# A change to a kernel

A Trainium2 kernel in Tile for eight cores. Each change is traced through the code before it is run; then its result is given, and at the end why.

## The inputs

From the reference program:

~~~python
kernel_name = 'mk_seq_postln_d1_jaxref_r2_72dee5'
_drawn_inputs = setup_float32
def setup_float32(seed: int=0):
    np.random.seed(seed)
    _w = jnp.asarray
    def _L0_attn_setup():
        import jax, jax.numpy as jnp
        import numpy as np
        D_MODEL = 512
        NUM_HEADS = 16
        B, S = (1, 2048)
        key = jax.random.key(0)
        kx, kq, kk, kv, ko = jax.random.split(key, 5)
        std = (1.0 / D_MODEL) ** 0.5
        def trunc(k):
            return std * jax.random.truncated_normal(k, -3.0, 3.0, (D_MODEL, D_MODEL), dtype=jnp.float32)
        return {'x': jax.random.normal(kx, (B, S, D_MODEL), dtype=jnp.float32), 'W_Q': trunc(kq), 'W_K': trunc(kk), 'W_V': trunc(kv), 'W_O': trunc(ko)}
    _L0_attn_in = _L0_attn_setup()
    def _L0_ffn_setup():
        import jax, jax.numpy as jnp
        import numpy as np
        B, S, D, E = (2, 1024, 512, 8)
        key = jax.random.key(0)
        ks = jax.random.split(key, 5)
        x = jax.random.normal(ks[0], (B, S, D), dtype=jnp.float32)
        router_w = jax.random.normal(ks[1], (E, D), dtype=jnp.float32) * 0.02
        router_b = jnp.zeros((E,), dtype=jnp.float32)
        expert_w = jax.random.normal(ks[2], (E, D, D), dtype=jnp.float32) * 0.02
        expert_b = jnp.zeros((E, D), dtype=jnp.float32)
        return {'x': x, 'router_w': router_w, 'router_b': router_b, 'expert_w': expert_w, 'expert_b': expert_b}
    _L0_ffn_in = _L0_ffn_setup()
    _d = {'L0_attn_x': _L0_attn_in['x'], 'L0_attn_W_Q': _L0_attn_in['W_Q'], 'L0_attn_W_K': _L0_attn_in['W_K'], 'L0_attn_W_V': _L0_attn_in['W_V'], 'L0_attn_W_O': _L0_attn_in['W_O'], 'L0_ffn_router_w': _L0_ffn_in['router_w'], 'L0_ffn_router_b': _L0_ffn_in['router_b'], 'L0_ffn_expert_w': _L0_ffn_in['expert_w'], 'L0_ffn_expert_b': _L0_ffn_in['expert_b']}
    _x0 = _d['L0_attn_x']
    _d['L0_attn_x'] = jax.random.normal(jax.random.fold_in(jax.random.key(0), 1), (8, 1024, 512), dtype=_x0.dtype)
    del _x0
    return _d
def setup_float32(seed=0):
    import zlib
    import numpy as np
    out = dict(_drawn_inputs(seed))
    spreads = {'L0_ffn_router_b': (0.0, 0.1), 'L0_ffn_expert_b': (0.0, 0.347)}
    factors = {}
    for name, (base, spread) in spreads.items():
        noise = np.random.default_rng([zlib.crc32(name.encode()), seed]).standard_normal(out[name].shape)
        drawn = base * np.exp(spread * noise) if base else spread * noise
        out[name] = jnp.asarray(drawn.astype(out[name].dtype))
    for name, factor in factors.items():
        out[name] = (out[name] * factor).astype(out[name].dtype)
    return out
def setup_inputs():
    return {k: jnp.asarray(v).astype(jnp.bfloat16) for k, v in setup_float32(0).items()}
~~~

## The kernel

This version passes the check below.

~~~python
from collections import deque
from contextlib import ExitStack
from concourse import mybir
import concourse.bass as bass
ALL = ("core_a", "core_b", "hbm")
def input_shard_spec():
    return {
        "L0_attn_x": (ALL, None, None),
        "L0_ffn_expert_w": (ALL, None, None),
    }
GROUPS = [(0, 1, 2, 3), (4, 5)]
GOF = {t: g for g, ts in enumerate(GROUPS) for t in ts}
NGS = [len(ts) + 7 for ts in GROUPS]
NG = max(NGS)
PER = [2.4, 1.4, 1.5, 1.4, 1.4]
BLOCKS = [(0, 256), (256, 256), (512, 256), (768, 128), (896, 128)]
def kernel(tc, ins, outs):
    nc = tc.nc
    bf = mybir.dt.bfloat16
    f32 = mybir.dt.float32
    ACT = mybir.ActivationFunctionType
    ALU = mybir.AluOpType
    AX = mybir.AxisListType
    out = outs[0]
    x = ins["L0_attn_x"].rearrange("b s d -> (b s) d")
    W = [ins["L0_attn_W_" + c] for c in "QKVO"]
    rw, rb = ins["L0_ffn_router_w"], ins["L0_ffn_router_b"]
    ew, eb = ins["L0_ffn_expert_w"], ins["L0_ffn_expert_b"]
    NT = 8
    groups = [list(range(8))]
    with ExitStack() as st:
        cst = st.enter_context(tc.sbuf_pool(name="cst", bufs=1))
        wk = st.enter_context(tc.sbuf_pool(name="wk", bufs=2))
        xgp = st.enter_context(tc.sbuf_pool(name="xgp", bufs=1))
        pp = st.enter_context(tc.sbuf_pool(name="pp", bufs=3))
        ps_s = st.enter_context(tc.psum_pool(name="ps_s", bufs=5))
        ps_m = st.enter_context(tc.psum_pool(name="ps_m", bufs=3))
        dr = st.enter_context(tc.tile_pool(name="dr", bufs=1, space=bass.MemoryType.DRAM))
        ident = cst.tile([128, 128], bf, name="ident")
        ones = cst.tile([128, 128], bf, name="ones")
        desc = cst.tile([128, 8], f32, name="desc")
        mhalf = cst.tile([128, 1], f32, name="mhalf")
        i32 = mybir.dt.int32
        trii = cst.tile([128, 128], bf, name="trii")
        tri = cst.tile([128, 128], bf, name="tri")
        thr = cst.tile([128, 8, 4], f32, name="thr")
        low = cst.tile([128, 8, 8], f32, name="low")
        tix = cst.tile([128, NG, 8], f32, name="tix")
        ohall = cst.tile([128, NT, 8], bf, name="ohall")
        wall = cst.tile([128, NT], f32, name="wall")
        ohpad = cst.tile([128, 2, 128], bf, name="ohpad")
        ebp = cst.tile([128, 512], bf, name="ebp")
        rbb = cst.tile([128, 8], bf, name="rbb")
        xn = cst.tile([128, NT, 512], bf, name="xn")
        wn = cst.tile([128, 4, 4, 512], bf, name="wn")
        en = cst.tile([128, 4, 512], bf, name="en")
        xv = x.rearrange("(t p) d -> p t d", p=128)
        def wv(i):
            return W[i].rearrange("(t p) d -> p t d", p=128)
        nc.sync.dma_start(out=xn[:, 0:2], in_=xv[:, 0:2])
        nc.scalar.dma_start(out=wn[:, 0], in_=wv(0))
        nc.sync.dma_start(out=wn[:, 1], in_=wv(1))
        nc.scalar.dma_start(out=wn[:, 2], in_=wv(2))
        nc.sync.dma_start(out=xn[:, 2:NT], in_=xv[:, 2:NT])
        nc.sync.dma_start(out=wn[:, 3], in_=wv(3))
        nc.sync.dma_start(out=en[:], in_=ew[0].rearrange("(t p) d -> p t d", p=128))
        rwn = cst.tile([8, 512], bf, name="rwn")
        nc.sync.dma_start(out=rwn[:], in_=rw[:, :])
        nc.vector.memset(ebp[:], 0.0)
        nc.sync.dma_start(out=ebp[0:8, :], in_=eb[:, :])
        nc.sync.dma_start(out=rbb[:], in_=rb[:].unsqueeze(0).to_broadcast([128, 8]))
        zer = cst.tile([128, 512], bf, name="zer")
        nc.vector.memset(zer[:], 0.0)
        nc.vector.memset(ones[:], 1.0)
        nc.vector.memset(mhalf[:], -0.5)
        nc.gpsimd.affine_select(out=ident[:], in_=ones[:], pattern=[[-1, 128]], compare_op=ALU.is_equal, fill=0.0, base=0, channel_multiplier=1)
        nc.vector.memset(ohpad[:], 0.0)
        nc.gpsimd.affine_select(out=tri[:], in_=ones[:], pattern=[[1, 128]], compare_op=ALU.is_gt, fill=0.0, base=0, channel_multiplier=-1)
        nc.gpsimd.affine_select(out=trii[:], in_=ones[:], pattern=[[1, 128]], compare_op=ALU.is_ge, fill=0.0, base=0, channel_multiplier=-1)
        nc.vector.memset(low[:], 1.0)
        nc.gpsimd.affine_select(out=low[:], in_=low[:], pattern=[[1, 8], [-1, 8]], compare_op=ALU.is_gt, fill=0.0, base=0, channel_multiplier=0)
        nc.gpsimd.iota(thr[:], pattern=[[0, 8], [128, 4]], base=0, channel_multiplier=0, allow_small_or_imprecise_dtypes=True)
        nc.gpsimd.iota(tix[:], pattern=[[1, NG], [0, 8]], base=0, channel_multiplier=0, allow_small_or_imprecise_dtypes=True)
        nc.gpsimd.iota(desc[:], pattern=[[-1, 8]], base=8, channel_multiplier=0, allow_small_or_imprecise_dtypes=True)
        xT = cst.tile([128, 4, 1024], bf, name="xT")
        wT = cst.tile([128, 4, 4, 512], bf, name="wT")
        eT = cst.tile([128, 4, 512], bf, name="eT")
        eTall = cst.tile([128, 8, 2048], bf, name="eTall")
        rwT = cst.tile([128, 4, 8], bf, name="rwT")
        QK = cst.tile([128, 4, 2, 1024], bf, name="QK")
        V = cst.tile([128, NT, 16, 33], bf, name="V")
        nc.vector.memset(V[:, :, :, 32:33], 1.0)
        rcall = cst.tile([128, NT, 16], f32, name="rcall")
        x1 = cst.tile([128, NT, 512], bf, name="x1")
        gat = [dr.tile([8, 128, 512], bf, name=f"gat{t}")[:] for t in range(3)]
        gat += [wn[:, 0:2].rearrange("p a b f -> p (a b) f"), wn[:, 2:4].rearrange("p a b f -> p (a b) f")]
        gat += [cst.tile([128, 8, 512], bf, name=f"gat{t}")[:] for t in range(5, 8)]
        xs = [dr.tile([n * 128, 512], bf, name=f"xs{g}") for g, n in enumerate(NGS)]
        ys = [dr.tile([n * 128, 512], bf, name=f"ys{g}") for g, n in enumerate(NGS)]
        yg = xn
        sloti = cst.tile([128, NT], i32, name="sloti")
        tei = [cst.tile([128, n], i32, name=f"tei{g}") for g, n in enumerate(NGS)]
        evac = [0]
        def copy_alt(o, i):
            evac[0] += 1
            if evac[0] % 2:
                nc.vector.tensor_copy(o, i)
            else:
                nc.scalar.copy(o, i)
        def transpose4(dst, srcs, cp):
            p = ps_m.tile([128, 4, 128], bf, name="tp", tag="m")
            for j, s in enumerate(srcs):
                nc.tensor.transpose(p[:, j], s, ident[:])
            cp(dst, p[:])
        def do_xT(t, cp):
            transpose4(xT[:, :, t * 128:(t + 1) * 128], [xn[:, t, c * 128:(c + 1) * 128] for c in range(4)], cp)
        def do_wT(i, c, cp):
            transpose4(wT[:, i, c].rearrange("p (t o) -> p t o", t=4), [wn[:, i, t, c * 128:(c + 1) * 128] for t in range(4)], cp)
        def do_qk(hg, t0, n, cp):
            for i0 in range(0, n, 256):
                pq = ps_m.tile([128, 2, 256], f32, name="pq", tag="m")
                ts = slice(t0 + i0, t0 + i0 + 256)
                for i in range(2):
                    for c in range(4):
                        nc.tensor.matmul(pq[:, i], wT[:, i, c, hg * 128:(hg + 1) * 128], xT[:, c, ts], start=c == 0, stop=c == 3)
                cp(QK[:, hg, :, ts], pq[:])
        def do_v(t, cp):
            pv = ps_m.tile([128, 512], f32, name="pv", tag="m")
            for c in range(4):
                nc.tensor.matmul(pv[:], xT[:, c, t * 128:(t + 1) * 128], wT[:, 2, c], start=c == 0, stop=c == 3)
            cp(V[:, t, :, 0:32], pv[:].rearrange("p (h d) -> p h d", h=16))
        vcp = nc.vector.tensor_copy
        st.enter_context(tc.manual_schedule(engines={mybir.EngineType.PE, mybir.EngineType.SP}))
        for t in range(2):
            do_xT(t, copy_alt)
        for i in range(2):
            for c in range(4):
                do_wT(i, c, copy_alt)
        for hg in range(4):
            do_qk(hg, 0, 256, vcp)
        for c in range(4):
            do_wT(2, c, copy_alt)
        for t in range(2):
            do_v(t, vcp)
        with tc.collective(replica_groups=groups, shared_outs=[eTall[:]] + gat, sems=NT + 1) as cc:
            def expert_bcast():
                inc = cc.remote_dma_broadcast_einops(eTall[:], eT[:].rearrange("p c o -> p (c o)"), remote_sem=cc.sems[NT], repeat="R p f -> S p R f")
                cc.wait_inc(cc.sems[NT], inc, acquire=[eTall[:]])
            def do_eT(c):
                transpose4(eT[:, c].rearrange("p (t o) -> p t o", t=4), [en[:, t, c * 128:(c + 1) * 128] for t in range(4)], vcp)
            def do_rwT():
                p = ps_m.tile([128, 4, 8], bf, name="tpr", tag="m")
                for c in range(4):
                    nc.tensor.transpose(p[:, c], rwn[:, c * 128:(c + 1) * 128], ident[0:8, 0:8])
                vcp(rwT[:], p[:])
            def layernorm(dst, h):
                st6 = wk.tile([128, 6], f32, name="st6")
                mv = wk.tile([128, 2], f32, name="mv")
                rs = wk.tile([128, 1], f32, name="rs")
                nc.vector.bn_stats(st6[:], h)
                nc.vector.bn_aggr(mv[:], st6[:])
                nc.vector.tensor_scalar_add(rs[:], mv[:, 1:2], 1e-5)
                nc.gpsimd.tensor_tensor(rs[:], rs[:], mhalf[:], op=ALU.pow)
                nc.vector.tensor_scalar(dst, h, mv[:, 0:1], rs[:], op0=ALU.subtract, op1=ALU.mult)
            yns = {}
            state = {}
            def post_yT(t):
                yT = wk.tile([128, 4, 128], bf, name="yT")
                transpose4(yT[:], [yns[t][:, c * 128:(c + 1) * 128] for c in range(4)], vcp)
                state[t] = dict(yT=yT)
            def post_o(t):
                yT = state[t]["yT"]
                po = ps_m.tile([128, 512], f32, name="po", tag="m")
                for c in range(4):
                    nc.tensor.matmul(po[:], yT[:, c], wT[:, 3, c], start=c == 0, stop=c == 3)
                h = wk.tile([128, 512], f32, name="h")
                nc.vector.tensor_add(h[:], po[:], xn[:, t])
                layernorm(x1[:, t], h[:])
            def post_x1T(t):
                x1T = wk.tile([128, 4, 128], bf, name="x1T", bufs=3)
                transpose4(x1T[:], [x1[:, t, c * 128:(c + 1) * 128] for c in range(4)], vcp)
                state[t]["x1T"] = x1T
            def post_router(t):
                x1T = state[t]["x1T"]
                pl = ps_m.tile([128, 8], f32, name="pl", tag="m")
                for c in range(4):
                    nc.tensor.matmul(pl[:], x1T[:, c], rwT[:, c], start=c == 0, stop=c == 3)
                lg = wk.tile([128, 8], f32, name="lg")
                lmax = wk.tile([128, 1], f32, name="lmax")
                nlm = wk.tile([128, 1], f32, name="nlm")
                ex = wk.tile([128, 8], f32, name="ex")
                sm = wk.tile([128, 1], f32, name="sm")
                oh = wk.tile([128, 8], f32, name="oh", bufs=3)
                m2 = wk.tile([128, 1], f32, name="m2")
                nc.vector.tensor_add(lg[:], pl[:], rbb[:])
                nc.vector.reduce_max(lmax[:], lg[:], axis=AX.X)
                nc.vector.tensor_scalar_mul(nlm[:], lmax[:], -1.0)
                nc.scalar.activation(ex[:], lg[:], ACT.Exp, bias=nlm[:], accum_out=sm[:])
                nc.vector.scalar_tensor_tensor(oh[:], lg[:], lmax[:], desc[:], op0=ALU.is_ge, op1=ALU.mult)
                nc.vector.reduce_max(m2[:], oh[:], axis=AX.X)
                if t in GOF:
                    nc.vector.tensor_scalar(ohall[:, t], oh[:], m2[:], None, op0=ALU.is_equal)
                else:
                    nc.vector.tensor_scalar(oh[:], oh[:], m2[:], None, op0=ALU.is_equal)
                nc.vector.reciprocal(wall[:, t:t + 1], sm[:])
                state[t].update(oh=oh)
            def post_bias(t):
                op = ohpad[:, t % 2]
                nc.vector.tensor_copy(op[:, 0:8], ohall[:, t] if t in GOF else state[t]["oh"][:])
                pt = ps_m.tile([128, 128], bf, name="pt", tag="m")
                nc.tensor.transpose(pt[:], op, ident[:])
                ohT = wk.tile([128, 128], bf, name="ohT")
                vcp(ohT[:], pt[:])
                acc = wk.tile([128, 512], f32, name="acc")
                pb = ps_m.tile([128, 512], f32, name="pb", tag="m")
                nc.tensor.matmul(pb[:], ohT[:], ebp[:], start=True, stop=True)
                if t in GOF:
                    nc.vector.tensor_add(acc[:], pb[:], yg[:, t])
                else:
                    vcp(acc[:], pb[:])
                state[t]["acc"] = acc
            def post_expert(t, e):
                x1T, acc, oh = state[t]["x1T"], state[t]["acc"], state[t]["oh"]
                pe = ps_s.tile([128, 512], f32, name="s") if t == 7 else ps_m.tile([128, 512], f32, name="pe", tag="m")
                for c in range(4):
                    nc.tensor.matmul(pe[:], x1T[:, c], eTall[:, e, c * 512:(c + 1) * 512], start=c == 0, stop=c == 3)
                nc.vector.scalar_tensor_tensor(acc[:], pe[:], oh[:, e:e + 1], acc[:], op0=ALU.mult, op1=ALU.add)
            def post_final(t):
                ot = wk.tile([128, 512], bf, name="ot")
                h2 = wk.tile([128, 512], f32, name="h2")
                nc.vector.scalar_tensor_tensor(h2[:], state[t]["acc"][:], wall[:, t:t + 1], x1[:, t], op0=ALU.mult, op1=ALU.add)
                layernorm(ot[:], h2[:])
                sb = t >= 3
                cc.remote_dma_broadcast_einops(gat[t], ot[:], remote_sem=cc.sems[t], repeat="R p f -> S p R f" if sb else "R p f -> S R p f")
            def post_store(t):
                sb = t >= 3
                cc.wait_inc(cc.sems[t], 16, acquire=[gat[t]])
                o = out[:, t * 128:t * 128 + 128, :]
                nc.sync.dma_start(out=o.rearrange("r p f -> p r f") if sb else o, in_=gat[t])
            def dispatch(g):
                ts = GROUPS[g]
                n, ng = len(ts), NGS[g]
                a, b = ts[0], ts[-1] + 1
                cum = ps_m.tile([128, n + 1, 8], f32, name="cum", tag="m")
                for t in range(n + 1):
                    if t < n:
                        nc.tensor.matmul(cum[:, t], tri[:], ohall[:, a + t], start=t == 0, stop=True, skip_group_check=True)
                    for u in range(t):
                        nc.tensor.matmul(cum[:, t], ones[:], ohall[:, a + u], start=False, stop=t == n and u == n - 1, skip_group_check=True)
                cnt = wk.tile([128, 8, 4], f32, name="cnt", bufs=1)
                T = wk.tile([128, 8], f32, name="T", bufs=1)
                S8 = wk.tile([128, 8, 8], f32, name="S8", bufs=1)
                S = wk.tile([128, 8], f32, name="S", bufs=1)
                En = wk.tile([128, 8], f32, name="En", bufs=1)
                S128 = wk.tile([128, 8], f32, name="S128", bufs=1)
                sl = wk.tile([128, 4, 8], f32, name="sl", bufs=1)
                slot = wk.tile([128, 4], f32, name="slot", bufs=1)
                ti = wk.tile([128, NG, 8], f32, name="ti", bufs=1)
                te = wk.tile([128, NG], f32, name="te", bufs=1)
                nc.vector.tensor_tensor(cnt[:], cum[:, n].unsqueeze(2).to_broadcast([128, 8, 4]), thr[:], op=ALU.is_gt)
                nc.vector.tensor_reduce(T[:], cnt[:], axis=AX.X, op=ALU.add)
                nc.vector.tensor_tensor(S8[:], T[:].unsqueeze(1).to_broadcast([128, 8, 8]), low[:], op=ALU.mult)
                nc.vector.tensor_reduce(S[:], S8[:], axis=AX.X, op=ALU.add)
                nc.vector.tensor_scalar_mul(S128[:], S[:], 128.0)
                nc.vector.tensor_tensor(sl[:, 0:n], cum[:, 0:n], S128[:].unsqueeze(1).to_broadcast([128, n, 8]), op=ALU.add)
                nc.vector.tensor_tensor(sl[:, 0:n], sl[:, 0:n], ohall[:, a:b], op=ALU.mult)
                nc.vector.tensor_reduce(slot[:, 0:n], sl[:, 0:n], axis=AX.X, op=ALU.add)
                nc.vector.tensor_copy(sloti[:, a:b], slot[:, 0:n])
                sc = []
                for t in ts:
                    i = nc.gpsimd.indirect_dma_start(out=xs[g][:, :], out_offset=bass.IndirectOffsetOnAxis(ap=sloti[:, t:t + 1], axis=0), in_=x1[:, t], in_offset=None)
                    for k in sc:
                        tc.declare_no_dep(i.ins, k.ins, reason="the scatters write distinct rows")
                    sc.append(i)
                state["sc", g] = sc
                nc.vector.tensor_add(En[:], S[:], T[:])
                nc.vector.tensor_tensor(ti[:, 0:ng], En[:].unsqueeze(1).to_broadcast([128, ng, 8]), tix[:, 0:ng], op=ALU.is_le)
                nc.vector.tensor_reduce(te[:, 0:ng], ti[:, 0:ng], axis=AX.X, op=ALU.add)
                nc.vector.tensor_scalar_min(te[:, 0:ng], te[:, 0:ng], 7.0)
                nc.vector.tensor_copy(tei[g][:], te[:, 0:ng])
            def gload(g):
                xg = xgp.tile([128, NG, 512], bf, name="xg")
                ng = NGS[g]
                ld = nc.sync.dma_start(out=xg[:, 0:ng], in_=xs[g][:, :].rearrange("(i p) d -> p i d", p=128))
                for k in state["sc", g]:
                    tc.add_manual_dep(ld.ins, k.ins.name, mybir.DependencyInfo(mybir.DependencyClass.Sync, mybir.DependencyReason.DATA), reason="reads the scattered rows")
                state["xg", g] = xg
            def gregs(g):
                _, state["regs", g] = nc.values_load_multi_w_load_instructions(
                    tei[g][0:1, :], engines=(mybir.EngineType.PE,), min_val=0, max_val=7,
                    skip_runtime_bounds_check_because="a count of expert ends clamped to 7")
            def gx(g, i):
                xgT = wk.tile([128, 4, 128], bf, name="xgT", bufs=2)
                transpose4(xgT[:], [state["xg", g][:, i, c * 128:(c + 1) * 128] for c in range(4)], vcp)
                state["g", g, i] = xgT
            def gm(g, i):
                xgT = state["g", g, i]
                r = state["regs", g][i]
                pe = ps_m.tile([128, 512], f32, name="pe", tag="m")
                for c in range(4):
                    nc.tensor.matmul(pe[:], xgT[:, c], eTall[:, bass.ds(r, 1), c * 512:(c + 1) * 512].rearrange("p a f -> p (a f)"), start=c == 0, stop=c == 3)
                ysb = wk.tile([128, 512], bf, name="ysb", bufs=3)
                nc.scalar.copy(ysb[:], pe[:])
                nc.scalar.dma_start(out=ys[g][i * 128:(i + 1) * 128, :], in_=ysb[:])
            def combine(g):
                for t in GROUPS[g]:
                    nc.gpsimd.indirect_dma_start(out=yg[:, t], out_offset=None, in_=ys[g][:, :], in_offset=bass.IndirectOffsetOnAxis(ap=sloti[:, t:t + 1], axis=0))
            def zero_xs():
                for g, n in enumerate(NGS):
                    nc.sync.dma_start(out=xs[g][:, :].rearrange("(i p) d -> p i d", p=128), in_=zer[:].unsqueeze(1).to_broadcast([128, n, 512]))
            def item(cost, f, *a):
                return cost, lambda: f(*a)
            def l_proj(q0, nq):
                ts = range(q0 // 128, (q0 + nq) // 128)
                return ([item(0.3, do_xT, t, vcp) for t in ts] + [item(1.05, do_qk, hg, q0, nq, vcp) for hg in range(4)]
                        + [item(1.05, do_v, t, vcp) for t in ts])
            def l_post(q0, nq):
                ts = range(q0 // 128, (q0 + nq) // 128)
                return ([item(0.3, post_yT, t) for t in ts] + [item(1.05, post_o, t) for t in ts]
                        + [item(0.3, post_x1T, t) for t in ts] + [item(0.2, post_router, t) for t in ts])
            def l_group(g):
                r = [item(0.5, gregs, g), item(0, gload, g), item(0.3, gx, g, 0)]
                for i in range(NGS[g]):
                    if i + 1 < NGS[g]:
                        r.append(item(0.3, gx, g, i + 1))
                    r.append(item(1.05, gm, g, i))
                return r
            def l_out(ts):
                r = []
                for t in ts:
                    r.append(item(0.35, post_bias, t))
                    if t not in GOF:
                        r += [item(1.05, post_expert, t, e) for e in range(8)]
                    r.append(item(0, post_final, t))
                    r.append(item(0, post_store, t))
                return r
            def merge(a, b):
                r, i = [], 0
                for k, v in enumerate(b):
                    r.append(v)
                    while i < len(a) and (i + 1) * len(b) <= (k + 1) * len(a):
                        r.append(a[i])
                        i += 1
                return r + a[i:]
            fill = deque()
            lazy = []
            clk = [0.0, 0.0]
            def lazily(delay, items):
                lazy.extend((clk[0] + delay, c, f) for c, f in items)
            def consume(budget):
                while budget > 0:
                    late = next((v for v in lazy if v[0] <= clk[0]), None)
                    if late and (clk[1] < 0 or not fill):
                        lazy.remove(late)
                        _, c, f = late
                        clk[1] += c
                    elif fill:
                        c, f = fill.popleft()
                        clk[1] = -0.7
                    else:
                        return
                    f()
                    budget -= c
                    clk[0] += c
            def start(g):
                dispatch(g)
                lazily(12, l_group(g) + [item(0, finish, g)])
            def finish(g):
                combine(g)
                lazily(8, l_out(GROUPS[g]))
            for bi, (q0, nq) in enumerate(BLOCKS):
                kpu = 512 // nq
                nkt = (q0 + nq) // 128
                nqt = nq // 128
                B = BLOCKS
                if bi == 0:
                    fill.extend(l_proj(256, 256) + [item(0.3, do_wT, 3, c, vcp) for c in range(4)] + [item(0.3, do_eT, c) for c in range(4)]
                                + [item(0.3, do_rwT), item(0, expert_bcast), item(0, zero_xs)])
                elif bi == 1:
                    fill.extend(merge(l_post(*B[0]), l_proj(512, 256)))
                elif bi == 2:
                    fill.extend(merge(l_post(*B[1]) + [item(0.5, start, 0)], l_proj(768, 256)))
                elif bi == 3:
                    fill.extend(l_post(*B[2]) + [item(0.5, start, 1)])
                elif bi == 4:
                    fill.extend(l_post(*B[3]) + [item(0, lambda: lazily(0, l_out((6,))))])
                per = PER[bi]
                for a in range(nqt):
                    yns[q0 // 128 + a] = wk.tile([128, 512], bf, name="yn", bufs=4)
                pend = None
                def av(hg, yp, kts, Ps, last):
                    for i, kt in enumerate(kts):
                        o0 = max(0, kt * 128 - q0)
                        for h in range(4):
                            for a in range(o0 // 128, nqt):
                                nc.tensor.matmul(yp[:, a, h], Ps[:, h, i * nq + a * 128 - o0:i * nq + a * 128 - o0 + 128], V[:, kt, hg * 4 + h],
                                                 start=kt == 0 and h == 0 and a == 0, stop=kt == nkt - 1 or (a == 0 and nqt == 2 and kt == nkt - 2), skip_group_check=True)
                    if last:
                        t0 = q0 // 128
                        rc = rcall[:, t0:t0 + nqt, hg * 4:hg * 4 + 4].unsqueeze(3)
                        nc.vector.reciprocal(rc, yp[:, :, :, 32:33])
                        for a in range(nqt):
                            nc.vector.tensor_tensor(yns[t0 + a][:, hg * 128:(hg + 1) * 128].rearrange("p (h d) -> p h d", h=4), yp[:, a, :, 0:32],
                                                    rcall[:, t0 + a, hg * 4:hg * 4 + 4].unsqueeze(2).to_broadcast([128, 4, 32]), op=ALU.mult)
                for hg in range(4):
                    yp = None
                    for k0 in range(0, nkt, kpu):
                        kts = list(range(k0, min(nkt, k0 + kpu)))
                        ss = []
                        for h in range(4):
                            s = ps_s.tile([128, 512], f32, name="s")
                            ss.append(s)
                        n = 0
                        for i, kt in enumerate(kts):
                            o0 = max(0, kt * 128 - q0)
                            n = i * nq + nq - o0
                            for h in range(4):
                                r = h * 32
                                nc.tensor.matmul(ss[h][:, i * nq:n], QK[r:r + 32, hg, 1, kt * 128:(kt + 1) * 128],
                                                 QK[r:r + 32, hg, 0, q0 + o0:q0 + nq], start=True, stop=True, tile_position=(r, 0))
                        Ps = pp.tile([128, 4, 512], bf, name="P")
                        for h in range(4):
                            nc.scalar.activation(Ps[:, h, 0:n], ss[h][:, 0:n], ACT.Exp, scale=float(32 ** -0.5))
                        for i, kt in enumerate(kts):
                            if kt * 128 >= q0:
                                v = Ps[:, :, i * nq:i * nq + 128]
                                nc.vector.tensor_tensor(v, v, trii[:].unsqueeze(1).to_broadcast([128, 4, 128]), op=ALU.mult)
                        clk[0] += 1.0
                        consume(per)
                        if pend is not None:
                            av(*pend)
                        if yp is None:
                            yp = ps_m.tile([128, nqt, 4, 33], f32, name="yp", tag="m")
                        pend = (hg, yp, kts, Ps, kts[-1] == nkt - 1)
                av(*pend)
                while bi < 4 and fill:
                    consume(0.1)
            fill.extend(l_post(*B[4]) + [item(0, lambda: lazily(0, l_out((7,))))])
            while fill or lazy:
                c = clk[0]
                consume(1.0)
                clk[0] = max(clk[0], c + 1.0)
~~~

## The check

Each version is built for the chip and then run in the instruction-level simulator with its race detector on. The run must end, and the outputs must be finite and agree with the reference within bounds. A version can fail by a data race, a semaphore race, a deadlock, NaN or inf, wrong values, a read of memory that it has not written, or a refusal by the build. The simulator fills memory that was never written with NaN and refuses most reads of bytes that still belong to an earlier tile. Tile gives a tile its slot at its first write; tiles of one tag take their slots in the order in which the code first writes them, while other ready work may be reordered; a deadlock over slots is found when the kernel is built. The race detector takes semaphore waits and drains, with what follows from them, as order. Queue order serves between TensorE's matmuls and transposes, except in the row-tile case below; on another engine it does not order a compute instruction's write after an earlier compute instruction's read, whatever the distance. It also counts as data races, when nothing orders them, two engines on one PSUM bank and 32-partition quadrant, reads included; two matmuls from different row tiles of one tiling mode into one bank and quadrant; and two Pool instructions in which different Q7 cores both read or both write the same 16 partitions, the cores being counted from each operand's start partition. A wait on an engine's compute instruction covers its earlier compute instructions. Most reads of SBUF or PSUM bytes last written under another tensor's name are refused, padding included.

## Change 1, to the kernel above

~~~diff
--- before.py
+++ after.py
@@ -2,6 +2,8 @@
 from contextlib import ExitStack
 from concourse import mybir
 import concourse.bass as bass
+from concourse.libnrt import ArmIdentity
+from concourse.replica_groups import get_dma_mask_from_physical
 ALL = ("core_a", "core_b", "hbm")
 def input_shard_spec():
     return {
@@ -14,6 +16,10 @@
 NG = max(NGS)
 PER = [2.4, 1.4, 1.5, 1.4, 1.4]
 BLOCKS = [(0, 256), (256, 256), (512, 256), (768, 128), (896, 128)]
+BY_LOGICAL = {a.logical: a for a in (ArmIdentity(k, n=128) for k in range(128))}
+def mask_to_0(arm, r):
+    base = arm.logical - arm.logical % 8
+    return get_dma_mask_from_physical(int(BY_LOGICAL[base + r]), int(BY_LOGICAL[base]))
 def kernel(tc, ins, outs):
     nc = tc.nc
     bf = mybir.dt.bfloat16
@@ -92,7 +98,7 @@
         nc.vector.memset(V[:, :, :, 32:33], 1.0)
         rcall = cst.tile([128, NT, 16], f32, name="rcall")
         x1 = cst.tile([128, NT, 512], bf, name="x1")
-        gat = [dr.tile([8, 128, 512], bf, name=f"gat{t}")[:] for t in range(3)]
+        gat = [dr.tile([8, 128, 512], bf, name=f"gat{t}")[:].rearrange("r p f -> p r f") for t in range(3)]
         gat += [wn[:, 0:2].rearrange("p a b f -> p (a b) f"), wn[:, 2:4].rearrange("p a b f -> p (a b) f")]
         gat += [cst.tile([128, 8, 512], bf, name=f"gat{t}")[:] for t in range(5, 8)]
         xs = [dr.tile([n * 128, 512], bf, name=f"xs{g}") for g, n in enumerate(NGS)]
@@ -227,16 +233,20 @@
                 nc.vector.scalar_tensor_tensor(acc[:], pe[:], oh[:, e:e + 1], acc[:], op0=ALU.mult, op1=ALU.add)
             def post_final(t):
                 ot = wk.tile([128, 512], bf, name="ot")
-                h2 = wk.tile([128, 512], f32, name="h2")
+                h2 = wk.tile([128, 512], f32, name="h")
                 nc.vector.scalar_tensor_tensor(h2[:], state[t]["acc"][:], wall[:, t:t + 1], x1[:, t], op0=ALU.mult, op1=ALU.add)
                 layernorm(ot[:], h2[:])
-                sb = t >= 3
-                cc.remote_dma_broadcast_einops(gat[t], ot[:], remote_sem=cc.sems[t], repeat="R p f -> S p R f" if sb else "R p f -> S R p f")
+                for arm in tc.SwitchCoreId([mybir.EngineType.Pool], n=128):
+                    r = arm.logical % 8
+                    if r == 0:
+                        cc.wait_inc(cc.sems[t], sum(mask_to_0(arm, k).bit_count() for k in range(1, 8)), acquire=[gat[t][:, 1:8]])
+                    else:
+                        to = BY_LOGICAL[arm.logical - r]
+                        cc.remote_dma(gat[t][:, r], ot[:], remote_sem=cc.sems[t], pid=to.pa.pnc, routing_id=arm.pa.rid, dma_engine_mask=mask_to_0(arm, r))
+                state["ot", t] = ot
             def post_store(t):
-                sb = t >= 3
-                cc.wait_inc(cc.sems[t], 16, acquire=[gat[t]])
-                o = out[:, t * 128:t * 128 + 128, :]
-                nc.sync.dma_start(out=o.rearrange("r p f -> p r f") if sb else o, in_=gat[t])
+                nc.sync.dma_start(out=out[0, t * 128:t * 128 + 128, :], in_=state["ot", t][:])
+                nc.sync.dma_start(out=out[1:8, t * 128:t * 128 + 128, :].rearrange("r p f -> p r f"), in_=gat[t][:, 1:8])
             def dispatch(g):
                 ts = GROUPS[g]
                 n, ng = len(ts), NGS[g]
~~~

### Trace

1. The diff, in order.
   - Imports and helpers: `ArmIdentity`, `get_dma_mask_from_physical`, the table `BY_LOGICAL`, and `mask_to_0(arm, r)`, a DMA engine mask for rank r to rank 0 of its group of eight.
   - `gat[0..2]`: the DRAM tiles `[8,128,512]` become views `[128,8,512]`.
   - `post_final`: `h2` takes the name "h". The broadcast gives way to a `tc.SwitchCoreId` on Pool. Rank 0 waits on `cc.sems[t]` and acquires `gat[t][:, 1:8]`; rank r > 0 sends `ot` to `gat[t][:, r]` on rank 0. `state["ot", t]` keeps the tile.
   - `post_store`: the wait of 16 goes. Two SP stores write `out[0]` from `ot` and `out[1:8]` from `gat[t][:, 1:8]`.

2. Shapes. A `gat[0]` view `[:, r]` has partition step 512 and 512 contiguous elements, 128 rows: `[128,512]`, equal to `ot`. `gat[3] = wn[:, 0:2].rearrange("p a b f -> p (a b) f")` is `[128,8,512]`, so the same index holds, and `gat[5..7]` are declared with that shape. `out[1:8, t*128:..., :].rearrange("r p f -> p r f")` is `[128,7,512]` against `gat[t][:, 1:8]`, also `[128,7,512]`. `out[0, ...]` is `[128,512]`. All agree, and every operand is bf16, so no DMA casts.

3. Tag "h". Does sharing make a slot cycle? `h` in `post_o` is written by `tensor_add`, read by `layernorm` in the same function, and done. `h2` is written and read by `layernorm` within `post_final`. Neither outlives its function, so with `bufs=2` each waits only for vector work that precedes it. Both are `[128,512]` f32, 2048 bytes per partition. Two slots named h2 disappear (4096 bytes saved), and no SBUF tile is added. No space fault.

4. Tile `ot`, two slots of 1024 bytes. It is now read by the remote DMA (ranks 1 to 7) and by the SP store. The two slots fill with the first two tiles, and the third needs the first's readers done. `l_out` puts `post_store(t)` immediately after `post_final(t)`, so SP's read of slot 0 is issued before the third `ot` is written. No reader depends on a later `ot`, so no cycle. How the switch reports its send's local completion to Tile is not shown.

5. Semaphore counts. Rank 0 waits on `sum(mask_to_0(arm, k).bit_count() for k in range(1, 8))`. Sender r uses `dma_engine_mask=mask_to_0(arm, r)`. For arm 0, `base = 0` and the terms use (k, 0), k = 1..7; for arm 3, `base = 0` and the mask uses (3, 0). For arm 10, r = 2, base 8, so (10, 8), which matches arm 8's term for k = 2. The sum is thus over exactly the seven senders' masks. Whether a remote DMA posts one increment per mask bit lies in the collective's code, which is left out; the Trainium skill does describe each participating engine posting a +1 when its data has landed. Since the wait is for the full sum on a semaphore used once per t, no partial subset can meet it. No semaphore race follows.

6. Deadlock. Rank 0's Pool blocks in `post_final(t)` until seven peers send tile t. Do those peers need anything later from rank 0? Their only other incoming data is `eTall`, through `expert_bcast`. Every `post_final(t)` uses expert results: t = 0..5 through `gm` and `combine`, t = 6, 7 through `post_expert`, all reading `eTall`. So on rank 0 the broadcast and its wait precede the first `post_final`. Peers have no `wait_inc` inside their arms. Their sends do not depend on rank 0's later Pool progress through the code printed. No cycle is visible.

7. Remote writes over `wn`. `gat[4]` covers `wn[:, 2:4]`, and `wn[:, 3]` is still read by `do_wT(3, c)` after the collective opens. Can a peer's `gat[4]` send land before rank 0's transposes read it? In block 0's `fill`, `do_wT(3, ...)` precedes `do_eT`, and PE is manually ordered. Rank 0's broadcast of `eT` follows `do_eT`'s evacuation, hence those reads. A peer's tile 4 was produced after its wait for all eight contributions to `eTall`. The chain is rank 0 read, rank 0 broadcast, peer wait, peer send. It closes for `wn[:, 0:2]` too, whose transposes come earlier still.

8. Rank 0's stores. Its Pool wait has `acquire=[gat[t][:, 1:8]]`, and the SP store reads exactly those columns afterwards. Column 0 is not received, and is not read, because `out[0]` comes from `ot`. Rank 0's `ot` is indeed batch row 0 under `input_shard_spec`. Rank 0's output is complete, and its `out[1:8]` part is ordered by the acquire.

9. Ranks 1 to 7. `post_store` stands outside the switch, so all eight cores execute `nc.sync.dma_start(out=out[1:8, ...], in_=gat[t][:, 1:8])`. Who writes `gat[t][:, 1:8]` there? In the old code each core broadcast to all, so each `gat[t]` received eight blocks. Now the only send goes to `to = BY_LOGICAL[arm.logical - r]`, which is rank 0. On core 3, `gat[t][:, 3]` names the destination on core 0, not a local write. No line writes core 3's own copy.

10. What core 3 reads then. For t = 0, `gat[0]` is a fresh DRAM tile: no memset, no DMA, nothing. The same holds for t = 1, 2, and for t = 5, 6, 7 in SBUF, the `cst` tiles `gat5` to `gat7`. For t = 3, 4 the bytes are weights from `wn`, finite but meaningless as outputs. Unwritten memory is filled with NaN, so the copy puts NaN in `out[1:8]` on cores 1 to 7.

11. Those cores' `out[0]` also receives their own `ot`. On core 3 that is batch row 3 stored in row 0, a finite wrong value. Both faults sit in full-size writes to `out` on seven cores. Does the check look at them? The lines that collect the outputs are left out. If only rank 0's copy counts and a plain DMA of NaN bytes is not objected to, step 8 gives a correct result. The kernel's former practice of storing the full result on each core fits a replicated output.

12. Weighing. Tags, shapes, slots, semaphore totals and the reuse of `wn` close. The one fault in the printed lines is certain on every schedule: seven cores copy never-written `gat` blocks into `out`, giving NaN there, with wrong finite rows beside it. NaN is met before a comparison of values. The residual chance of a pass is that only the group's first core is judged, which the design of a gather to rank 0 seems to suppose. The forecast is NaN in the outputs of cores 1 to 7, with considerable doubt.

Verdict before the run: it produces NaN or inf (chance of passing: 42 in 100).

### Result

The version read memory that it had not written, or went out of bounds.

~~~text
concourse.bass_interp.WorkerFailure: Worker process crashed during simulation: 2 (exit code 1), 3 (exit code 1), 4 (exit code 1), 5 (exit code 1), 6 (exit code 1), 7 (exit code 1), 8 (exit code 1)
Worker 2 raised RuntimeError: Attempt to read data for sbuf tensor gat6_170 (id: 35) accessed memory that's uninitialized
(The other workers' errors are in this exception's `raised`, and on stderr.)
~~~

## Trying a fix

Steps 9 and 10 found this fault. Workers 2 to 8, likely ranks 1 to 7, copy received columns that only rank 0 gets; worker 2's `gat6_170` is `gat[6]`, read by the second store of `post_store(6)`. Both stores belong in rank 0's arm.

~~~diff
--- before.py
+++ after.py
@@ -241,11 +241,9 @@
                     if r == 0:
                         cc.wait_inc(cc.sems[t], sum(mask_to_0(arm, k).bit_count() for k in range(1, 8)), acquire=[gat[t][:, 1:8]])
+                        nc.gpsimd.dma_start(out=out[0, t * 128:t * 128 + 128, :], in_=ot[:])
+                        nc.gpsimd.dma_start(out=out[1:8, t * 128:t * 128 + 128, :].rearrange("r p f -> p r f"), in_=gat[t][:, 1:8])
                     else:
                         to = BY_LOGICAL[arm.logical - r]
                         cc.remote_dma(gat[t][:, r], ot[:], remote_sem=cc.sems[t], pid=to.pa.pnc, routing_id=arm.pa.rid, dma_engine_mask=mask_to_0(arm, r))
-                state["ot", t] = ot
-            def post_store(t):
-                nc.sync.dma_start(out=out[0, t * 128:t * 128 + 128, :], in_=state["ot", t][:])
-                nc.sync.dma_start(out=out[1:8, t * 128:t * 128 + 128, :].rearrange("r p f -> p r f"), in_=gat[t][:, 1:8])
             def dispatch(g):
                 ts = GROUPS[g]
@@ -343,5 +341,4 @@
                         r += [item(1.05, post_expert, t, e) for e in range(8)]
                     r.append(item(0, post_final, t))
-                    r.append(item(0, post_store, t))
                 return r
             def merge(a, b):
~~~

Ranks 1 to 7 now only send, so they read no `gat` block, and rank 0's stores wait inside their arm for that arm's count. Pool on rank 0 may be held by the second store, but the peers need nothing from it later than its expert broadcast. No space is added. The risks are a refusal of plain DMAs in the arm, a semaphore total that the crash hid, and a check that also judges the outputs of the other ranks. Chance of passing: 66 in 100.

The patched version passed the check.

The pass confirms that the peers need neither the `gat` reads nor any store of their own to satisfy this check; the patched version was not run on a chip. Of rank 0's two stores only the second waits for the arm's count; the first reads `ot`, which the count does not cover. The patch cures the fault and keeps the gather. It gives up the SP queue for these stores: on rank 0 the second store can hold later Pool work until the peers' blocks arrive. The forecast's other risks, a refused DMA and a hidden wrong total, did not show.

## Why change 1 failed

The deciding rule, that unwritten bytes may as a rule not be read, comes from the check. A wait supplies no data: a store after the join waits for the largest count over the arms, and the join pads the other arms up to it, so the peers do not hang but go on to read their own `gat`.

On a chip the seven cores would copy stale bytes into their `out`; whether anyone reads those, or whether `out` is shared, is not printed.

The trace in hindsight. The cause was right, but the predicted symptom was not: the run ended in a refused read, not NaN in an output. Steps 9 and 10 decided it.

Step 10, "so the copy puts NaN in `out[1:8]`", is false for `gat6`: the read itself is refused. Step 12, "NaN is met before a comparison of values", repeats it.

Step 6, "Rank 0's Pool blocks", is false of the failing version: its `wait_inc` on `cc.sems[t]`, without `block_collective=True`, executes nothing. Step 8's "Its Pool wait" is the same error; the later SP store waits.

Step 11's second fault, row 0 on the peers, is gone in the patched version, where only rank 0 stores. Its doubt is settled too: the peers' read is refused whichever outputs are judged, and the patched version passes with no store on the peers. Step 5's increments per mask bit rested on left-out code.

To carry over. When a broadcast becomes a gather to one core, check every later read of the receive buffer on the other cores: where those cores run it, as they do when it stands outside the switch, they read their own copy, which the gather does not fill.
